# A change to a kernel

A Trainium2 kernel in raw Bass. Each change is traced through the code before it is run; then its result is given, and at the end why.

## The inputs

From the reference program:

~~~python
kernel_name = 'mk_xattn_seq_d2_seqx_r2_98df86'
~~~

The reference program's inputs, by name, type and shape:

~~~text
x: float32 [16, 256, 512]
ctx_1024: float32 [16, 256, 512]
mask_BxSxS2_bk0: bool [16, 256, 256]
L0_xattn_qn_w: float32 [512]
L0_xattn_qn_b: float32 [512]
L0_xattn_cn_w: float32 [512]
L0_xattn_cn_b: float32 [512]
L0_xattn_n2_w: float32 [512]
L0_xattn_n2_b: float32 [512]
L0_xattn_q_w: float32 [512, 512]
L0_xattn_kv_w: float32 [512, 1024]
L0_xattn_proj_w: float32 [512, 512]
L0_xattn_proj_b: float32 [512]
L0_xattn_fc1_w: float32 [512, 2048]
L0_xattn_fc1_b: float32 [2048]
L0_xattn_fc2_w: float32 [2048, 512]
L0_xattn_fc2_b: float32 [512]
L1_xattn_Wq1: float32 [16, 512, 32]
L1_xattn_Wk1: float32 [16, 512, 32]
L1_xattn_Wv1: float32 [16, 512, 32]
L1_xattn_Wq2: float32 [16, 512, 32]
L1_xattn_Wk2: float32 [16, 512, 32]
L1_xattn_Wv2: float32 [16, 512, 32]
L1_xattn_ln1_g: float32 [512]
L1_xattn_ln1_b: float32 [512]
L1_xattn_ln2_g: float32 [512]
L1_xattn_ln2_b: float32 [512]
L1_xattn_ln3_g: float32 [512]
L1_xattn_ln3_b: float32 [512]
L1_xattn_fc1_w: float32 [512, 512]
L1_xattn_fc1_b: float32 [512]
L1_xattn_fc2_w: float32 [512, 512]
L1_xattn_fc2_b: float32 [512]
~~~

## The kernel

This version passes the check below. Parts that the changes do not touch are left out, as marked.

~~~python
import math
from contextlib import ExitStack
import numpy as np
import concourse.bass as bass
from concourse import mybir
F32 = mybir.dt.float32
F32R = mybir.dt.float32r
BF16 = mybir.dt.bfloat16
I32 = mybir.dt.int32
U8 = mybir.dt.uint8
ALU = mybir.AluOpType
ACT = mybir.ActivationFunctionType
AX_X = mybir.AxisListType.X
P = 128
B, S, C = 16, 256, 512
H = 16
DH = C // H
KC = C // P
HC = P // DH
# ... lines 20 to 26 left out
UNITS = KC * TT * 2
# ... lines 28 to 59 left out
class Signals(dict):
# ... lines 61 to 66 left out
    def clear(self):
        self.nc.clear_and_free_semaphores(list(self.values()))
BASE = 16512
KB = 1024
SLOT = 16 * KB
# ... lines 72 to 74 left out
class Room:
    def __init__(self, nc, kind, start, size):
        self.nc, self.kind, self.at, self.end = nc, kind, start, start + size
        assert self.end <= ROOM_END
    def __call__(self, name, shape, dt=F32):
        t = self.nc.alloc_sbuf_tensor_at(f"{self.kind}_{name}", shape, dt, offset=BASE + self.at)
        self.at += (math.prod(shape[1:]) * SIZE[dt] + 31) // 32 * 32
        assert self.at <= self.end, (self.kind, name)
# ... lines 83 to 114 left out
def attention_phase(nc, kind, x_src, ctx_src, mask_src, dst, mats, vecs, common, last):
    masked_ctx, causal, cross = kind == "mask", kind == "causal", kind == "cross"
    lengths = not masked_ctx
# ... lines 118 to 127 left out
    def squares(b):
        return (causal and not (isinstance(b, int) and b == 0)
                or masked_ctx and not (isinstance(b, int) and b == 0)
                or cross and not (isinstance(b, int) and b <= 1))
# ... lines 132 to 138 left out
    if masked_ctx:
# ... lines 140 to 149 left out
        prob = r("prob", [P, 4, TT, S])
        V = r("v", [P, TT, H, DH])
        z32 = r("z32", [P, KC, S])
        probT = room(5 * SLOT, SLOT)("probT", [P, 8, 512])
# ... lines 154 to 173 left out
        raw = [probT[:, 0:4, :], probT[:, 4:8, :], prob[:].rearrange("p u t s -> p u (t s)"), stage[:]]
    else:
        xT = [rest(f"xT_{part}", [P, KC, S], F32R) for part in ("hi", "lo")]
        probT = rest("probT", [P, 8, 512])
        prob = rest("prob", [P, 4, TT, S])
# ... lines 179 to 207 left out
    if causal:
# ... lines 209 to 213 left out
        raw = [room(REST + at * KB, 8 * KB)(f"raw{i}", [P, KC, C])[:] for i, at in enumerate((44, 52, 36))]
# ... lines 215 to 240 left out
    where = dict(zip(
        {"mask": ("SC0", "SC1", "SC2", "SC3", "PT", "O", "W0", "W1"),
         "causal": ("SC0", "SC1", "W1", "O", "SC2", "SC3", "W0", "PT"),
         "cross": ("SC0", "SC1", "W0", "O", "SC2", "SC3", "W1", "PT")}[kind],
        banks(nc, kind, {
            "mask": ("scores0", "scores1", "scores2", "scores3", "probsT", "attended", "work0", "work1"),
            "causal": ("scores0", "scores1", "work1", "attended", "scores2", "scores3", "work0", "probsT"),
            "cross": ("scores0", "scores1", "work0", "attended", "scores2", "scores3", "work1", "probsT")}[kind])))
    SC = [where[f"SC{i}"] for i in range(HC)]
    PT, O, W0, W1 = where["PT"], where["O"], where["W0"], where["W1"]
    HALF = C // 2
    T_BANK = (W1, O) if causal else (SC[2], SC[3], SC[2], SC[3])
    def t_bank(b, k):
        if cross and isinstance(b, int) and b == 0:
            return W1 if k == 1 else W0
        if cross and k >= 2:
            return W1 if k == 3 else W0
        return T_BANK[k]
    def turned_rows(b, k):
        if squares(b):
            return t32[k // 2][:, k % 2] if masked_ctx else t32[k][:]
        return t_bank(b, k)[:].rearrange("p (c t) -> p c t", c=2)
    def project_bank(b, t):
        return SC[2 + t] if isinstance(b, int) and b == B else W1
# ... lines 265 to 271 stand in the diff
    def where_vecs():
        if masked_ctx:
            return [(wraw[:, i, :], v) for i, v in enumerate(vecs[0:4])]
        out = [(g_rep[:], vecs[0].partition_broadcast(P)), (b_rep[:], vecs[1].partition_broadcast(P))]
        if cross:
            out += [(f1b[:], vecs[2]), (f2b[:], vecs[3].partition_broadcast(P)),
                    (g3[:], vecs[4].partition_broadcast(P)), (b3[:], vecs[5].partition_broadcast(P))]
        return out
    NV = len(where_vecs()) + (2 if cross else 0)
    WIDTH = (P, S) if causal else (S, S)
    FROM = (0, P) if causal else (0, S)
    def sync(sp):
        def load_rows(b, first=False):
            if not first:
                if masked_ctx and (not isinstance(b, int) or b > 1):
                    hold(sp, s["rows_stored"], 2 * IT * (b - 1), s)
                else:
                    hold(sp, s["t_ps"], NP * b, s)
                if cross:
                    hold(sp, s["x_seen"], b, s)
# ... lines 292 to 299 left out
        def rows_by_quads(b):
            if not isinstance(b, int) or b > 2:
                hold(sp, s["t_ps"], NP * (b - 1) + 2, s)
            for t in range(TT):
                at = x_src[bass.ds(b, 1), t * P:(t + 1) * P]
                for q in range(QUADS):
                    sp.dma_start(x_quads[t][q * QUAD:(q + 1) * QUAD],
                                 at[:, :, q * P:(q + 1) * P].rearrange("o (a j) c -> j (o a) c", j=QUAD)
                                 ).then_inc(s["x_quads_loaded"], IT)
        def rows_to_see(b):
            hold(sp, s["x_seen"], b, s)
            if isinstance(b, int) and b <= 2:
# ... lines 312 to 397 left out
        def turn(b, prev=True, nxt=True, after=True, late=True):
# ... lines 399 to 424 left out
            elif after:
                load_rows(b + 2)
            if not cross and isinstance(b, int) and b == B:
# ... lines 428 to 434 left out
        yield from turn(0, prev=False, late=False)
# ... lines 436 to 443 left out
        yield from turn(B, nxt=False, after=False)
# ... lines 445 to 450 left out
    def gpsimd(pool):
# ... lines 452 to 488 left out
        def gain(b, k):
            hold(pool, s["t_ps"], NP * b + k + 1, s)
            at = 2 * (k // 2)
            for i in range(2):
                ch = 2 * (k % 2) + i
                ins = pool.tensor_scalar(t32[k // 2][:, k % 2, i, :], t32[k // 2][:, k % 2, i, :],
                                         wcol[:, at, ch:ch + 1], wcol[:, at + 1, ch:ch + 1], ALU.mult, ALU.add)
            ins.then_inc(s["t_act"], 1)
        def turned_hi(b, k):
            if k % 2 == 0 and not (isinstance(b, int) and b == 0):
# ... lines 499 to 518 left out
        def query0(b, c):
            n = KC * b + c + 1
            if c > 0 or not isinstance(b, int) or b > 0:
# ... lines 522 to 561 left out
        def turn(b, prev=True, cur=True, nxt=True):
            if masked_ctx:
                if nxt:
                    normalise(b + 1)
                elif cur:
# ... lines 567 to 665 left out
        yield from turn(0, prev=False)
# ... lines 667 to 670 left out
        if lengths:
# ... lines 672 to 674 left out
        yield from turn(B, cur=False, nxt=False)
# ... lines 676 to 678 left out
    def scalar(act):
        def matrix_hi(i, quarters=range(KC)):
            act.wait_ge(s[f"stage_loaded{i}"], IT)
            for k in quarters:
                act.activation(W[i][:, 0, k], raw[i][:, k], ACT.Copy, scale=-SCALE if i == 0 else 1.0
                               ).then_inc(s["w_hi_done"], 1)
        def turned(b, k):
            act.wait_ge(s["t_ps"], NP * b + k + 1)
            if masked_ctx:
                at = 2 * (k // 2)
                for i in range(2):
                    ch = 2 * (k % 2) + i
                    ins = act.activation(t32[k // 2][:, k % 2, i, :], turned_rows(b, k)[:, i], ACT.Identity,
                                         scale=wcol[:, at, ch:ch + 1], bias=wcol[:, at + 1, ch:ch + 1])
                ins.then_inc(s["t_act"], 1)
                return
            if causal and k == 1 and (not isinstance(b, int) or b > 0):
                act.wait_ge(s["v_ps"], 2 * b)
            to = (xT if k < 2 else cT)[0][:, 2 * (k % 2):2 * (k % 2) + 2, :]
            act.activation(to, turned_rows(b, k), ACT.Copy).then_inc(s["t_hi"], 1)
        def qk(b, c):
            n = KC * b + c + 1
            act.wait_ge(s["qk_ps"], n)
            if c >= 2 or not isinstance(b, int) or b > 0:
                act.wait_ge(s["s_ready"], n - 2)
            elif cross:
                act.wait_ge(last["s_ready"], KC * B + c - 1)
            G = QK_BANK
            act.activation(QK[:, c % 2, 1:3, :], G[:].rearrange("p (a s) -> p a s", a=2), ACT.Copy
                           ).then_inc(s["qk_hi"], 1)
        def values(b, h):
            act.wait_ge(s["v_ps"], 2 * b + h + 1)
            if not isinstance(b, int) or b > 0:
                act.wait_ge(s["av_done"], KC * b - (0 if h else 2))
            act.activation(V[:, :, h * H // 2:(h + 1) * H // 2, :],
                           V_BANK[:].rearrange("p (t h d) -> p t h d", t=TT, d=DH), ACT.Copy
                           ).then_inc(s["v_ready"], 1)
        def exps(b, u):
            act.wait_ge(s["masked"], UNITS * b + u + 1)
            c, h = u // HC, u % HC
            for qt in range(TT):
                w = WIDTH[qt]
                ins = act.activation(prob[:, u % 4, qt, 0:w], SC[h][:, FROM[qt]:FROM[qt] + w], ACT.Exp,
                                     bias=low[:, u % 4, qt:qt + 1], scale=-1.0,
                                     accum_out=sums[:, c // 2, qt, HC * (c % 2) + h:HC * (c % 2) + h + 1])
            ins.then_inc(s["exp_done"], 1)
        def copy(b, u):
            c = u // HC
            act.wait_ge(s["pt_ready"], UNITS * b + u + 1)
# ... lines 728 to 734 stand in the diff
        def attended(b, c, n=1):
            act.wait_ge(s["av_done"], KC * b + c + n)
            act.wait_ge(s["nan_done"], KC * b + c + n)
            for i in range(n):
                at = S * ((c + i) % 2)
                act.activation(OT[(c + i) % 2][:], O[:, at:at + S], ACT.Identity,
                               bias=nan0[:, (c + i) % KC:(c + i) % KC + 1]).then_inc(s["ot_done"], 1)
        def post_hi(b, p):
            if cross:
                act.wait_ge(s["post_ps"], 2 * (b - 1) + p + 1)
                for i in range(2):
                    ch = 2 * p + i
                    ins = act.activation(x2T[0][:, ch, :], POST_BANK[p][:, i * S:(i + 1) * S], ACT.Identity,
                                         scale=gb_col[:, 0, ch:ch + 1])
            else:
                act.wait_ge(s["z_done"], KC * (b - 1) + 2 * p + 3)
                if p == 0 and (not isinstance(b, int) or b > 1):
                    act.wait_ge(s["proj_ps"], TT * (b - 1))
                ins = act.activation(zT[0][:, 2 * p:2 * p + 2, :], z32[:, 2 * p:2 * p + 2, :], ACT.Copy)
            ins.then_inc(s["post_hi"], 1)
        def last_relu(b):
            for m in range(KC):
                act.wait_ge(s["f1_ps"], 2 * (b - 1) + m + 1)
                act.activation(h32[:, m, :], END_BANK[m][:, 0:S], ACT.Relu, bias=f1c[:, m:m + 1]
                               ).then_inc(s["f1_act"], 1)
        def relu(b, p):
            act.wait_ge(s["f1_ps"], 2 * (b - 1) + p + 1)
            act.wait_ge(s["bias_done"], 1)
            for i in range(2):
                m = 2 * p + i
                ins = act.activation(h32[:, m, :], (W0 if p else W1)[:, i * S:(i + 1) * S], ACT.Relu,
                                     bias=f1c[:, m:m + 1])
# ... lines 767 to 777 stand in the diff
                copy(b, 0)
                copy(b, 1)
                copy(b, 2)
            if prev:
                post_hi(b, 1)
            if not cur:
                yield ROOM
                yield ROOM
                return
            copy(b, 3)
            if prev:
                values(b, 1)
            if not nxt:
                yield ROOM
            for u in (4, 5, 6):
                exps(b, u)
            exps(b, 7)
            qk(b, 2)
            copy(b, 4)
            copy(b, 5)
# ... lines 798 to 802 left out
            if not prev:
                values(b, 1)
            if not nxt:
                yield ROOM
            for u in (8, 9, 10):
                exps(b, u)
            pair_kept(b, 0)
            exps(b, 11)
            qk(b, 3)
# ... lines 812 to 817 left out
            for u in (12, 13, 14):
                exps(b, u)
            exps(b, 15)
            if not prev:
                matrix_hi(3)
            if nxt:
                qk(b + 1, 0)
# ... lines 825 to 831 left out
            if nxt:
                values(b + 1, 0)
            else:
                yield ROOM
        def causal_turn(b, prev, cur, nxt):
# ... lines 837 to 839 left out
            if cur and prev:
                values(b, 0)
            if not cur:
                yield ROOM
            if cur:
                for u in (0, 1, 2):
                    exps(b, u)
            if cur and prev:
                attended(b, -2, 2)
            elif prev:
                attended(b, -1)
            if cur:
                exps(b, 3)
# ... lines 853 to 855 left out
                qk(b, 2)
# ... lines 857 to 862 left out
                for u in (4, 5, 6):
                    exps(b, u)
                exps(b, 7)
                if not nxt:
                    values(b, 1)
# ... lines 868 to 872 left out
                qk(b, 3)
# ... lines 874 to 878 left out
            elif cur:
                yield ROOM
            if cur:
# ... lines 882 to 889 left out
                exps(b, 8)
                if not nxt:
                    yield ROOM
                exps(b, 9)
                if nxt:
                    values(b, 1)
                exps(b, 10)
                attended(b, 0, 2)
                exps(b, 11)
# ... lines 899 to 905 left out
            if nxt:
                qk(b + 1, 0)
            if cur:
# ... lines 909 to 913 left out
                exps(b, 12)
                exps(b, 13)
                exps(b, 14)
                if not nxt:
                    attended(b, 2)
                exps(b, 15)
# ... lines 920 to 923 left out
            if cur and nxt:
                copy(b, 14)
                qk(b + 1, 1)
            elif cur:
# ... lines 928 to 930 left out
            copy(b, -1)
            attended(b, -1)
            post_hi(b, 0)
            post_hi(b, 1)
            last_relu(b)
        def cross_turn(b, prev, cur, nxt):
            if prev:
                copy(b, -1)
            if cur and prev:
                for u in (0, 1, 2):
                    exps(b, u)
            if prev:
                attended(b, -2, 2)
            if cur:
                exps(b, 3)
                qk(b, 2)
                copy(b, 0)
                copy(b, 1)
                copy(b, 2)
                values(b, 0)
# ... lines 951 to 964 stand in the diff
                values(b, 1)
            if prev:
                post_hi(b, 0)
                post_hi(b, 1)
            if cur:
                exps(b, 8)
                if nxt and not prev:
                    turned(b + 1, 2)
                exps(b, 9)
                if nxt and not prev:
                    turned(b + 1, 3)
                exps(b, 10)
                exps(b, 11)
                if prev:
                    values(b, 1)
                copy(b, 8)
            if prev:
                relu(b, 0)
            if cur:
# ... lines 984 to 993 left out
            if cur:
                if not prev:
                    copy(b, 11)
                exps(b, 12)
                exps(b, 13)
                exps(b, 14)
                if not nxt:
                    attended(b, 2)
                if nxt and not prev:
                    qk(b + 1, 0)
                exps(b, 15)
            if nxt and prev:
                qk(b + 1, 0)
# ... lines 1007 to 1011 left out
            if nxt:
                qk(b + 1, 1)
# ... lines 1014 to 1018 left out
        if masked_ctx:
# ... lines 1020 to 1032 left out
            qk(0, 0)
            exps(0, 0)
            values(0, 0)
            for u in (1, 2, 3):
                exps(0, u)
            qk(0, 1)
            yield OPENED
        if causal:
# ... lines 1041 to 1049 left out
            qk(0, 0)
            values(0, 0)
            qk(0, 1)
            yield OPENED
        if cross:
# ... lines 1055 to 1061 left out
            qk(0, 0)
            yield OPENING
            qk(0, 1)
            yield OPENING
            for u in (0, 1, 2):
                exps(0, u)
# ... lines 1068 to 1082 left out
    def vector(dve):
# ... lines 1084 to 1092 left out
        def turn_over(b, k):
# ... lines 1094 to 1101 left out
            if cross:
# ... lines 1103 to 1105 left out
                if isinstance(b, int) and b == 2:
# ... lines 1107 to 1120 left out
            if isinstance(b, int) and b == 0:
                dve.wait_ge(last["t_act"], KC * MLP_TURNS)
            elif not isinstance(b, int) or b > 1:
# ... lines 1124 to 1127 left out
        def front(b):
            dve.wait_ge(s["x_loaded"], IT * (b + 1))
            if masked_ctx and isinstance(b, int) and b == 0:
# ... lines 1131 to 1144 left out
            elif masked_ctx:
# ... lines 1146 to 1179 left out
        def cuts(b, c):
# ... lines 1181 to 1183 left out
            dve.tensor_scalar(cut[:, c % 2, :], PT[:, 0:S], 0.0, None, ALU.not_equal, ALU.add,
                              accum_out=lens[:, one]).then_inc(s["len_ready"], 1)
            dve.wait_ge(s["len_ready"], n)
# ... lines 1187 to 1191 left out
        def mask_floats(b):
            dve.wait_ge(s["m_loaded"], IT * (b + 1))
            if not isinstance(b, int) or b > 0:
                dve.wait_ge(s["masked"], UNITS * b)
# ... lines 1196 to 1199 left out
        def masks_and_minima(b, u):
# ... lines 1201 to 1205 left out
            if cross:
                dve.wait_ge(s["s_ready"], KC * b + c + 1)
                ins = dve.tensor_reduce(low[:, u % 4, :], SC[h][:].rearrange("p (t k) -> p t k", t=TT), AX_X,
                                        ALU.min)
            else:
                for qt in range(TT):
                    at = slice(FROM[qt], FROM[qt] + WIDTH[qt])
                    extra = tri[:, at] if causal else mask[:, qt, :]
                    ins = dve.tensor_tensor_reduce(SC[h][:, at], SC[h][:, at], extra, 1.0, F32_MAX, ALU.add,
                                                   ALU.min, low[:, u % 4, qt:qt + 1])
            ins.then_inc(s["masked"], 1)
        def over_sums(b, p):
            dve.wait_ge(s["exp_done"], UNITS * b + 2 * HC * (p + 1))
# ... lines 1219 to 1221 left out
        def normed(b, p):
            dve.wait_ge(s["z_ps"], 2 * b + p + 1)
            at = 2 * (p % 2)
            dve.tensor_tensor(z32[:, at:at + 2, :], OT[:].rearrange("p (c s) -> p c s", c=2),
                              O[:].rearrange("p (c s) -> p c s", c=2), ALU.mult).then_inc(s["z_done"], 2)
        def attended(b, c, n=1):
            dve.wait_ge(s["z_ps"], KC * b + c + n)
            c = c % KC
            some, at = slice(HC * (c % 2), HC * (c % 2 + n)), S * (c % 2)
            own = rs[:, :, some]
            chain.done(dve.reciprocal(own, sums[:, c // 2, :, some]))
            chain.wait()
            chain.done(dve.tensor_tensor(own, own, m_cur[:].unsqueeze(2).to_broadcast([P, TT, HC * n]), ALU.mult))
            chain.wait()
            dve.tensor_tensor(z[:, :, c * P:(c + n) * P].rearrange("p t (h d) -> p t h d", h=HC * n),
                              O[:, at:at + n * S].rearrange("p (t h d) -> p t h d", t=TT, h=HC * n),
                              own.unsqueeze(3).to_broadcast([P, TT, HC * n, DH]), ALU.mult).then_inc(s["z_done"], n)
# ... lines 1239 to 1245 left out
        def normed_rows(b, res=res):
            dve.wait_ge(s["lnrstd"], 2 * (b - 1) + 1)
            for t in range(TT):
                ins = dve.tensor_scalar(res[:, t], res[:, t], minus_mean[0][:, t:t + 1], rstd[0][:, t:t + 1],
                                        ALU.add, ALU.mult)
            ins.then_inc(s["res_done"], 1)
# ... lines 1252 to 1324 left out
        def mask_turn(b, prev, cur, nxt, after=True):
# ... lines 1326 to 1354 left out
            elif nxt:
# ... lines 1356 to 1360 left out
            elif nxt:
# ... lines 1362 to 1368 left out
            elif nxt:
# ... lines 1370 to 1392 left out
            elif nxt:
# ... lines 1394 to 1396 left out
        def causal_turn(b, prev, cur, nxt):
# ... lines 1398 to 1409 left out
            elif not cur:
# ... lines 1411 to 1413 left out
            elif prev:
# ... lines 1415 to 1480 left out
        def cross_turn(b, prev, cur, nxt, after):
            if cur and prev:
                minima(b, 0)
            if nxt and prev:
                front(b + 1)
            if cur and prev:
                cuts(b, 1)
                qk_lo(b, 2)
            if prev:
                attended(b, -2, 2)
            if cur and prev:
                rows_kept(b)
            if nxt and prev:
                rows_seen(b + 1)
            if prev:
                add_z(b)
            if cur and prev:
                minima(b, 1)
            if prev:
                row_stats()
# ... lines 1501 to 1512 stand in the diff
                turned(b + 1, 0)
            if prev:
                post_lo(b, 0)
                post_lo(b, 1)
            if cur:
                minima(b, 2, (2, 3))
            if nxt and prev:
                turned(b + 1, 1)
            if prev:
                chain.done(dve.tensor_copy(m0[:], keep[:, bass.ds((b - 1) * TT, TT)]))
                chain.wait()
            if nxt and not prev:
                turned(b + 1, 2)
                turned(b + 1, 3)
            if cur:
                cuts(b, 3)
            if not prev:
                shift_parts()
            if nxt and prev:
# ... lines 1532 to 1574 left out
        def last_sums():
            dve.wait_ge(s["exp_done"], UNITS * B)
            own = rs[:, :, HC:]
            chain.done(dve.reciprocal(own, sums[:, 1, :, HC:]))
            chain.wait()
            chain.done(dve.tensor_tensor(own, own, m_cur[:].unsqueeze(2).to_broadcast([P, TT, HC]), ALU.mult))
# ... lines 1581 to 1594 left out
        def cross_end(b):
# ... lines 1596 to 1631 left out
            for t in range(TT):
                dve.wait_ge(s["proj_ps"], TT * (b - 1) + t + 1)
                chain.done(dve.scalar_tensor_tensor(out=c_in[:, t], in0=SC[t][:], scalar=m0[:, t:t + 1],
# ... lines 1635 to 1648 left out
        def turn(b, prev=True, cur=True, nxt=True, after=True):
# ... lines 1650 to 1653 left out
            elif cross:
# ... lines 1655 to 1659 left out
        if masked_ctx:
            front(0)
            dve.wait_ge(s["columns_ps"], 1)
            dve.tensor_copy(wcol[:].rearrange("p v k -> p k v"),
                            PT[:, 0:4 * KC].rearrange("p (k v) -> p k v", k=KC)).then_inc(s["columns_ready"], 1)
# ... lines 1665 to 1734 left out
        yield from turn(0, prev=False)
# ... lines 1736 to 1745 left out
        yield from turn(B, cur=False, nxt=False)
        if cross:
            dve.sem_inc(common.s["past_cross"], 1)
    def tensor(pe):
        def turn_over(b, k):
            src = x_in if k < 2 else c_in
            if k % 2 == 0:
                if masked_ctx and k == 0 and isinstance(b, int) and b == 0:
                    pe.wait_ge(s["first_ready"], TT)
                elif masked_ctx:
                    pe.wait_ge(s["x_ready"], 4 * b + k + 2)
                elif k == 0:
# ... lines 1758 to 1767 left out
        def values(b, h, half, part=None):
            t = half
            ins = product(pe, V_BANK[:, t * HALF:(t + 1) * HALF],
                          lambda k, a: cT[a][:, k, t * P:(t + 1) * P],
                          lambda k, c: W[2][:, c, k, h * HALF:(h + 1) * HALF], part)
            if half and part != 0:
                ins.then_inc(s["v_ps"], 1)
# ... lines 1775 to 1777 left out
        def keys(b, c, half=None):
            ins = product(pe, QK_BANK[:, S:2 * S], lambda k, a: W[1][:, a, k, c * P:(c + 1) * P],
                          lambda k, p: cT[p][:, k, :], half)
            if half != 0:
                ins.then_inc(s["qk_ps"], 1)
        def energies0(b, c):
            n = KC * b + c + 1
            pe.wait_ge(s["e0_in"], n)
            if c > 0:
                turned_free(b, c - 1)
            elif not isinstance(b, int) or b > 0:
                turned_free(b - 1, KC - 1)
            if c == 1 and isinstance(b, int) and b == 0:
                pe.wait_ge(s["len_ready"], 1)
            for n, (a, p) in enumerate(PASSES):
                ins = pe.matmul(PT[:, 0:S], Q0[:, a, :], QK[:, c % 2, 2 + p, :], start=(n == 0), stop=(n == 2))
            ins.then_inc(s["e0_ps"], 1)
        def scores(b, c):
            n = KC * b + c + 1
            r = c % 2
            pe.wait_ge(s["qk_lo"], n)
            if lengths:
# ... lines 1800 to 1806 stand in the diff
                    for h in range(HC):
                        own = slice(h * DH, (h + 1) * DH)
                        ins = pe.matmul(SC[h][:, at], QK[own, r, 1 - a, qt * P:(qt + 1) * P],
                                        QK[own, r, 2 + p, 0:WIDTH[qt]], start=(m == 0),
                                        stop=(masked_ctx and m == 2))
                if lengths:
                    for h in range(HC):
                        own = slice(h * DH, (h + 1) * DH)
                        ins = pe.matmul(SC[h][:, at], ones[own, :], cut[own, r, 0:WIDTH[qt]],
                                        start=False, stop=True)
            ins.then_inc(s["s_ready"], 1)
        def turn_probs(b, u):
# ... lines 1819 to 1834 stand in the diff
        def attend(b, c, n=1):
            pe.wait_ge(s["z_done"], KC * b + c + 1)
            for c in range(c, c + n):
                pe.wait_ge(s["copied"], UNITS * b + HC * (c + 1))
                if c % 2 == 0:
                    pe.wait_ge(s["v_ready"], 2 * b + 1 + c // 2)
                at = S * (c % 2)
                for kt in range(TT):
                    q0 = P if causal and kt else 0
                    for h in range(HC):
                        ins = pe.matmul(O[h * DH:(h + 1) * DH, at + q0:at + S], V[:, kt, HC * (c % KC) + h, :],
                                        probT[:, (HC * c + h) % 8, kt * S:kt * S + S - q0],
                                        start=(kt == 0), stop=(kt == 1))
                ins.then_inc(s["av_done"], 1)
        def attended(b, c, n=1):
            pe.wait_ge(s["ot_done"], KC * b + c + n)
            for i in range(n):
                for qt in range(TT):
                    at = S * (c % 2) + (n * qt + i) * P
                    ins = pe.transpose(O[:, at:at + P], OT[(c + i) % 2][:, qt * P:(qt + 1) * P], ident[:])
            ins.then_inc(s["z_ps"], n)
        def turn_sums(b, p):
            pe.wait_ge(s["rs_done"], 2 * b + p + 1)
            pe.wait_ge(s["ot_done"], 2 * b + p + 1)
            for i in range(2):
                for qt in range(TT):
                    ins = pe.transpose(O[:, i * S + qt * P:i * S + (qt + 1) * P],
                                       rs32[:, qt, HC * i:HC * (i + 1)].rearrange("p h d -> p (h d)"), ident[:])
# ... lines 1863 to 1891 left out
        def cross_end(b):
# ... lines 1893 to 1912 left out
            for t in range(TT):
                for k in range(KC):
                    if t == 0:
                        pe.wait_ge(s["f1_lo"], 2 * (b - 1) + k + 1)
                    for n, (a, p) in enumerate(PASSES):
                        ins = pe.matmul(SC[t][:], hT[a][:, k, t * P:(t + 1) * P], W[4][:, p, k, :],
# ... lines 1919 to 1935 left out
        def scores_taken(b, u):
            pe.wait_ge(s["exp_done"], UNITS * b + u + 1)
        def mask_end(b):
            attend(b, -2, 2)
            yield ROOM
            pe.wait_ge(s["post_lo"], 2 * b - 1)
            project(b, 0, 0)
            turn_sums(b, -1)
            project(b, 1, 0)
            pe.wait_ge(s["post_lo"], 2 * b)
            project(b, 0, 1)
            project(b, 1, 1)
        def mask_turn(b, prev, cur, nxt):
            if prev:
                scores(b, 0)
                attend(b, -2, 2)
                pe.wait_ge(s["qk_lo"], KC * b + 1)
                queries(b, 1)
                keys(b, 1)
            turn_probs(b, 0)
# ... lines 1956 to 1962 stand in the diff
            if prev:
                values(b, 1, 1)
            turn_probs(b, 3)
            scores(b, 1)
            pe.wait_ge(s["qk_lo"], KC * b + 2)
            queries(b, 2)
            keys(b, 2)
            turn_probs(b, 4)
            turn_probs(b, 5)
            if prev:
# ... lines 1973 to 1979 stand in the diff
                yield ROOM
            if prev:
                project(b, 0, 1)
            else:
                values(b, 1, 1)
            turn_probs(b, 7)
            if not nxt:
                yield ROOM
            scores(b, 2)
            attend(b, 0, 2)
            pe.wait_ge(s["qk_lo"], KC * b + 3)
            queries(b, 3).then_inc(s["x_left"], 1)
            keys(b, 3)
# ... lines 1993 to 1999 stand in the diff
                yield ROOM
            if prev:
                pe.wait_ge(s["proj_read"], TT * (b - 1) + 2)
                project(b, 1, 0)
                project(b, 1, 1)
            turn_probs(b, 11)
            if not nxt:
                yield ROOM
            scores(b, 3)
            if nxt and prev:
                pe.wait_ge(s["qk_lo"], KC * (b + 1))
                pe.wait_ge(s["t_lo"], NP * (b + 1) + 2)
                queries(b + 1, 0)
                pe.wait_ge(s["t_lo"], NP * (b + 2))
                keys(b + 1, 0)
            elif nxt:
                pe.wait_ge(s["qk_lo"], KC * (b + 1))
                pe.wait_ge(s["t_lo"], NP * (b + 1) + 2)
                queries(b + 1, 0)
            turn_probs(b, 12)
            turn_probs(b, 13)
            if nxt and not prev:
                pe.wait_ge(s["t_lo"], NP * (b + 2))
                keys(b + 1, 0)
            if nxt:
                if prev:
                    pe.wait_ge(s["proj_read"], TT * b + 1)
# ... lines 2027 to 2033 stand in the diff
            else:
                yield ROOM
            turn_probs(b, 15)
        def causal_turn(b, prev, cur, nxt):
            if prev:
                turn_probs(b, -1)
            if cur:
                scores(b, 0)
            else:
                yield ROOM
            if cur and prev:
                attend(b, -2, 2)
            if not cur:
                attend(b, -1)
                yield ROOM
                yield ROOM
                attended(b, -1)
                return
            pe.wait_ge(s["qk_lo"], KC * b + 2)
            queries(b, 2)
            turn_probs(b, 0)
            energies0(b, 1)
            keys(b, 2, 0)
            turn_probs(b, 1)
# ... lines 2058 to 2064 stand in the diff
            turn_probs(b, 3)
            scores(b, 1)
            if not nxt:
# ... lines 2068 to 2083 stand in the diff
            else:
                yield ROOM
            turn_probs(b, 7)
            if not nxt:
                yield ROOM
            scores(b, 2)
            attend(b, 0, 2)
            if nxt:
                pe.wait_ge(s["t_lo"], NP * (b + 1) + 1)
                pe.wait_ge(s["qk_lo"], KC * (b + 1))
                queries(b + 1, 0, 0)
            energies0(b, 3)
            if nxt:
                pe.wait_ge(s["t_lo"], NP * (b + 2))
                queries(b + 1, 0, 1)
            else:
                yield ROOM
                yield ROOM
            turn_probs(b, 8)
            if nxt:
# ... lines 2104 to 2110 stand in the diff
            else:
                yield ROOM
            turn_probs(b, 11)
            scores(b, 3)
            if not nxt:
                attend(b, 2)
            if nxt:
                pe.wait_ge(s["qk_lo"], KC * (b + 1) + 1)
                queries(b + 1, 1)
# ... lines 2120 to 2138 stand in the diff
                values(b + 1, 0, 1)
        def cross_turn(b, prev, cur, nxt):
            if prev:
                turn_probs(b, -1)
                scores(b, 0)
                attend(b, -2, 2)
                pe.wait_ge(s["qk_lo"], KC * b + 2)
                queries(b, 2)
                keys(b, 2)
                turn_probs(b, 0)
            if cur and prev:
                energies0(b, 1)
                pe.wait_ge(s["proj_read"], TT * (b - 1) + 1)
                values(b, 0, 0)
                turn_probs(b, 1)
# ... lines 2154 to 2160 stand in the diff
            if cur:
                scores(b, 1)
                pe.wait_ge(s["qk_lo"], KC * b + 3)
                queries(b, 3)
                keys(b, 3)
                turn_probs(b, 4)
            if cur:
                energies0(b, 2)
                turn_probs(b, 5)
            if nxt and not prev:
                scores_taken(b, 6)
# ... lines 2172 to 2182 stand in the diff
                pe.wait_ge(s["t_lo"], NP * (b + 1) + 2)
                scores(b, 2)
                pe.wait_ge(s["v_ready"], 2 * b + 2)
                turn_over(b + 1, 2)
# ... lines 2187 to 2194 stand in the diff
                    pe.wait_ge(s["qk_lo"], KC * (b + 1))
                else:
                    pe.wait_ge(s["f1_lo"], 2 * (b - 1))
                post_turn(b - 1, 0)
                pe.wait_ge(s["z_done"], KC * b + 1)
                post_turn(b - 1, 1)
            if cur:
                energies0(b, 3)
                if prev:
                    values(b, 1, 1)
            if prev:
                feed1(b, 0, (0,))
            if cur:
                if not prev:
                    pe.wait_ge(last["z_done"], KC * B + 1)
                attend(b, 0, 2)
                turn_probs(b, 8)
            if prev:
                feed1(b, 0, (1,))
# ... lines 2214 to 2220 stand in the diff
                feed1(b, 1, (0,))
                attended(b, 0, 2)
                feed1(b, 1, (1,))
            else:
                attended(b, 0, 2)
                pe.wait_ge(s["t_lo"], NP * (b + 2))
                shift_through()
            if cur:
                turn_probs(b, 11)
                scores(b, 3)
                if not nxt:
                    attend(b, 2)
            if nxt:
                if prev:
                    pe.wait_ge(s["f1_act"], 2 * (b - 1) + 1)
                    pe.wait_ge(s["t_lo"], NP * (b + 1) + 2)
                else:
                    pe.wait_ge(s["bias_done"], 1)
                queries(b + 1, 0)
                if prev:
                    pe.wait_ge(s["t_lo"], NP * (b + 2))
                keys(b + 1, 0)
            if cur:
                turn_probs(b, 12)
            if prev:
                pe.wait_ge(s["f1_lo"], 2 * b)
                feed2(b, 0)
            else:
                pe.wait_ge(s["bias_done"], 1)
            if cur:
                if not nxt:
                    attended(b, 2)
                turn_probs(b, 13)
            if nxt:
                pe.wait_ge(s["qk_lo"], KC * (b + 1) + 1)
                queries(b + 1, 1)
                energies0(b + 1, 0)
# ... lines 2258 to 2267 stand in the diff
                turn_probs(b, 14)
            if nxt and prev:
                keys(b + 1, 1)
            elif nxt:
                keys(b + 1, 1, 1)
        def turn(b, prev, cur, nxt):
            if cross and not cur:
                cross_end(b)
            elif cross:
                cross_turn(b, prev, cur, nxt)
            elif masked_ctx and not cur:
                yield from mask_end(b)
            else:
                yield from (mask_turn if masked_ctx else causal_turn)(b, prev, cur, nxt)
        def first_queries():
            first_product(QK_BANK[:, 0:S], 0, lambda k, a: W[0][:, a, k, 0:P], lambda k, p: xT[p][:, k, :], 0)
        def first_keys():
            first_product(QK_BANK[:, S:2 * S], 1, lambda k, a: W[1][:, a, k, 0:P], lambda k, p: cT[p][:, k, :],
                          NP - 2).then_inc(s["qk_ps"], 1)
        def first_values():
            pe.wait_ge(s["w_lo_done"], 3 * KC)
            values(0, 0, 0)
            values(0, 0, 1)
        if masked_ctx:
            pe.wait_ge(s["pool_setup"], 1)
            pe.wait_ge(s["vec_loaded"], IT * NV)
            for k in range(KC):
                for q in range(QUADS):
                    ins = pe.matmul(PT[q * QUAD:(q + 1) * QUAD, 4 * k:4 * k + 4],
# ... lines 2297 to 2308 left out
            values(0, 0, 0)
            scores(0, 0)
            values(0, 0, 1)
            queries(0, 1)
            keys(0, 1)
            yield OPENED
        if causal:
# ... lines 2316 to 2323 left out
            keys(0, 1)
            yield OPENED
        if cross:
            pe.wait_ge(last["v_ready"], 2 * B)
# ... lines 2328 to 2344 left out
            keys(0, 0)
# ... lines 2346 to 2349 left out
            pe.wait_ge(last["copied"], UNITS * (B - 1) + 12)
            energies0(0, 0)
            keys(0, 1, 0)
            yield OPENING
            keys(0, 1, 1)
            pe.wait_ge(s["len_ready"], 1)
            yield OPENING
            pe.wait_ge(last["exp_done"], UNITS * B)
            pe.wait_ge(last["copied"], UNITS * B - 2)
# ... lines 2359 to 2363 left out
            keys(0, 2)
            turn_probs(0, 0)
            pe.wait_ge(last["copied"], UNITS * B)
            energies0(0, 1)
            pe.wait_ge(s["w_lo_done"], 3 * KC)
            values(0, 0, 0)
# ... lines 2370 to 2385 left out
def mlp_phase(nc, x_src, dst, normed, w1, w2, n_w, n_b, b1, b2, common, last):
# ... lines 2387 to 2410 left out
    for n, bank in enumerate(banks(nc, "mlp", ("acc2", "acc3", "turned0", "turned1", "acc0", "acc1", "f1_0", "f1_1"))):
# ... lines 2412 to 2424 left out
    def sync(sp):
# ... lines 2426 to 2429 left out
        def normed_rows(b):
            hold(sp, s["xn_ready"], NT * (b + 1), s)
            sp.dma_start(n_t[bass.ds(b, 1)].rearrange("o p t c -> p (o t) c"), xn[:]).then_inc(s["xn_kept"], IT)
            hold(sp, s["t_ps"], KC * b, s)
            hold(sp, s["xn_kept"], IT * b, s)
            for q in range(QUADS):
                sp.dma_start(by_quad[q * QUAD:(q + 1) * QUAD],
                             n_q[bass.ds(b, 1), :, q * P:(q + 1) * P].rearrange("o (a j) f -> j (o a) f", j=QUAD)
                             ).then_inc(s["quads_loaded"], IT)
# ... lines 2439 to 2457 left out
        def turn(b, last=False):
            if not last:
# ... lines 2460 to 2463 left out
                if isinstance(b, int) and b == 0:
                    sp.wait_ge(s["w_lo"], 8)
                normed_rows(b + 1)
# ... lines 2467 to 2497 left out
    def scalar(act):
        def matrix_hi(i, quarters=range(4)):
            act.wait_ge(s[f"stage_loaded{i % 2}"], IT * (i // 2 + 1))
            for k in quarters:
                act.activation(part_of(0, i)[:, k, :], stage[:, i % 2, k, :], ACT.Copy).then_inc(s["w_hi"], 1)
# ... lines 2503 to 2561 left out
    def vector(dve):
# ... lines 2563 to 2574 left out
        def apply(b):
            dve.wait_ge(s["rstd_ready"], b + 1)
            if not isinstance(b, int) or b > 1:
                dve.wait_ge(s["xn_kept"], IT * (b - 1))
            elif b == 1:
# ... lines 2580 to 2675 left out
    def tensor(pe):
# ... lines 2677 to 2695 left out
        def down(b, m, first=False):
# ... lines 2697 to 2699 left out
            for t in range(NT):
                if first and m == 0:
                    if t == 0:
                        pe.wait_ge(last["copied"], HC * KC * B)
                    elif t == 1:
# ... lines 2705 to 2712 left out
                elif t == NT - 1:
# ... lines 2714 to 2748 left out
def two_layers(nc, a, out):
# ... lines 2750 to 2758 left out
    normed = nc.dram_tensor("normed_rows", [B, S, C], F32).ap()
# ... lines 2760 to 2821 left out
~~~

## The check

Each version is built for the chip and then run in the instruction-level simulator with its race detector on. The run must end, and the outputs must be finite and agree with the reference within bounds. A version can fail by a data race, a semaphore race, a deadlock, NaN or inf, wrong values, a read of memory that it has not written, or a refusal by the build. The simulator fills memory that was never written with NaN and refuses most reads of bytes that still belong to an earlier tile. The race detector takes semaphore waits and drains, with what follows from them, as order. Queue order serves between TensorE's matmuls and transposes, except in the row-tile case below; on another engine it does not order a compute instruction's write after an earlier compute instruction's read, whatever the distance. It also counts as data races, when nothing orders them, two engines on one PSUM bank and 32-partition quadrant, reads included; two matmuls from different row tiles of one tiling mode into one bank and quadrant; and two Pool instructions in which different Q7 cores both read or both write the same 16 partitions, the cores being counted from each operand's start partition. A wait on an engine's compute instruction covers its earlier compute instructions. Most reads of SBUF or PSUM bytes last written under another tensor's name are refused, padding included.

## Change 1, to the kernel above

~~~diff
--- before.py
+++ after.py
@@ -265,7 +265,11 @@
     QK_BANK = W1 if cross else W0
     V_BANK = W0 if cross else W1
     POST_BANK = (W1, O) if cross else (SC[2], O)
-    PT_BANK = (SC[0], SC[1], PT, PT)
+    def shared(b):
+        return isinstance(b, int) and (b == B - 1 or cross and b == 0)
+    def probs_bank(b, u):
+        h = u % HC
+        return PT if h == 3 or h == 2 and shared(b) else SC[h]
     END_BANK = (W0, PT, SC[2], SC[3])
     s = Signals(nc, kind)
     stored = common.s[f"{kind}_stored"]
@@ -728,7 +732,7 @@
             if u % HC == 0 and (c >= 2 or not isinstance(b, int) or b > 0):
                 act.wait_ge(s["av_done"], KC * b + c - 1)
             n = sum(WIDTH)
-            act.activation(probT[:, u % 8, 0:n], PT_BANK[u % HC][:, 0:n], ACT.Copy).then_inc(s["copied"], 1)
+            act.activation(probT[:, u % 8, 0:n], probs_bank(b, u)[:, 0:n], ACT.Copy).then_inc(s["copied"], 1)
         def pair_kept(b, p):
             act.wait_ge(s["av_done"], KC * b + 2 * p + 2)
             act.activation(OT[:], O[:], ACT.Copy).then_inc(s["ot_done"], 1)
@@ -767,11 +771,12 @@
             ins.then_inc(s["f1_act"], 1)
         def mask_turn(b, prev, cur, nxt):
             if cur and prev:
-                for u in (0, 1, 2):
-                    exps(b, u)
+                exps(b, 0)
+                exps(b, 1)
             if prev:
                 pair_kept(b, -1)
             if cur and prev:
+                exps(b, 2)
                 exps(b, 3)
                 qk(b, 1)
             if cur:
@@ -951,14 +956,24 @@
                 copy(b, 3)
                 for u in (4, 5, 6):
                     exps(b, u)
-                exps(b, 7)
-                qk(b, 3)
-                copy(b, 4)
-                copy(b, 5)
+                if not prev:
+                    exps(b, 7)
+                    qk(b, 3)
+                    copy(b, 4)
+                    copy(b, 5)
+                else:
+                    copy(b, 4)
+                    exps(b, 7)
+                    copy(b, 5)
+                    copy(b, 6)
+                    qk(b, 3)
             if nxt:
                 turned(b + 1, 0)
+            if cur and prev:
+                copy(b, 7)
+            if nxt:
                 turned(b + 1, 1)
-            if cur:
+            if cur and not prev:
                 copy(b, 6)
                 copy(b, 7)
             if not prev:
@@ -1501,12 +1516,13 @@
                 ln_var(b, 0)
             if cur:
                 cuts(b, 2)
+            if prev:
+                normed_rows(b)
+            if cur:
                 qk_lo(b, 3)
             if nxt and not prev:
                 turned(b + 1, 0)
                 turned(b + 1, 1)
-            if prev:
-                normed_rows(b)
             if cur:
                 minima(b, 2, (0, 1))
             if nxt and prev:
@@ -1800,7 +1816,7 @@
                 pe.wait_ge(s["cut_ready"], n)
             if c > 0 or not isinstance(b, int) or b > 0:
                 pe.wait_ge(s["exp_done"], UNITS * b + HC * c)
-                pe.wait_ge(s["copied"], UNITS * b + HC * c - 2)
+                pe.wait_ge(s["copied"], UNITS * b + HC * c - 1)
             for qt in range(TT):
                 at = slice(FROM[qt], FROM[qt] + WIDTH[qt])
                 for m, (a, p) in enumerate(PASSES):
@@ -1819,16 +1835,23 @@
             n = UNITS * b + u + 1
             h = u % HC
             pe.wait_ge(s["exp_done"], n)
-            if h == 3:
+            own = isinstance(b, int) and b == B if u < 0 else shared(b)
+            if h == (2 if own else 3):
+                probs_free(b, u // HC)
+            if h == 3 and (own or cross and u < 0):
                 pe.wait_ge(s["copied"], n - 1)
             at = 0
             for kt in range(TT):
                 for qt in range(TT):
                     if kt * P < WIDTH[qt]:
-                        ins = pe.transpose(PT_BANK[h][:, at:at + P], prob[:, u % 4, qt, kt * P:(kt + 1) * P],
+                        ins = pe.transpose(probs_bank(b, u)[:, at:at + P], prob[:, u % 4, qt, kt * P:(kt + 1) * P],
                                            ident[:])
                         at += P
             ins.then_inc(s["pt_ready"], 1)
+        def probs_free(b, c):
+            turned_free(b, c)
+            if lengths and not (isinstance(b, int) and KC * b + c + 1 >= KC * B):
+                pe.wait_ge(s["len_ready"], KC * b + c + 2)
         def turned_free(b, c):
             if c > 0 or not isinstance(b, int) or b > 0:
                 pe.wait_ge(s["copied"], UNITS * b + HC * c)
@@ -1956,7 +1979,6 @@
             turn_probs(b, 1)
             if prev:
                 turn_sums(b, -1)
-            turned_free(b, 0)
             turn_probs(b, 2)
             pe.wait_ge(s["v_ready"], 2 * b + 1)
             values(b, 1, 0)
@@ -1973,7 +1995,6 @@
                 pe.wait_ge(s["post_lo"], 2 * b)
                 pe.wait_ge(s["v_ready"], 2 * b + 2)
                 project(b, 0, 0)
-            turned_free(b, 1)
             turn_probs(b, 6)
             if not nxt:
                 scores_taken(b, 7)
@@ -1993,7 +2014,6 @@
             turn_probs(b, 8)
             turn_probs(b, 9)
             turn_sums(b, 0)
-            turned_free(b, 2)
             turn_probs(b, 10)
             if not nxt:
                 scores_taken(b, 11)
@@ -2027,7 +2047,6 @@
                 else:
                     pe.wait_ge(s["v_ready"], 2 * b + 2)
                 values(b + 1, 0, 0)
-            turned_free(b, 3)
             turn_probs(b, 14)
             if nxt:
                 values(b + 1, 0, 1)
@@ -2058,7 +2077,6 @@
             if prev:
                 attended(b, -2, 2)
             keys(b, 2, 1)
-            pe.wait_ge(s["len_ready"], KC * b + 2)
             turn_probs(b, 2)
             pe.wait_ge(s["v_ready"], 2 * b + 1)
             values(b, 1, 0)
@@ -2068,16 +2086,18 @@
                 values(b, 1, 1)
             pe.wait_ge(s["qk_lo"], KC * b + 3)
             queries(b, 3)
+            if nxt:
+                keys(b, 3, 0)
             energies0(b, 2)
             turn_probs(b, 4)
-            keys(b, 3, 0)
+            keys(b, 3, 1 if nxt else 0)
             turn_probs(b, 5)
-            keys(b, 3, 1)
+            if not nxt:
+                keys(b, 3, 1)
             if nxt:
                 values(b, 1, 1, 0)
             else:
                 yield ROOM
-            pe.wait_ge(s["len_ready"], KC * b + 3)
             turn_probs(b, 6)
             if nxt:
                 values(b, 1, 1, 1)
@@ -2104,7 +2124,6 @@
                 keys(b + 1, 0)
             turn_probs(b, 9)
             attended(b, 0, 2)
-            pe.wait_ge(s["len_ready"], KC * b + 4)
             turn_probs(b, 10)
             if nxt:
                 values(b + 1, 0, 0)
@@ -2120,19 +2139,16 @@
             else:
                 yield ROOM
             if nxt:
+                keys(b + 1, 1, 0)
                 energies0(b + 1, 0)
             turn_probs(b, 12)
             if nxt:
-                keys(b + 1, 1, 0)
+                keys(b + 1, 1, 1)
             else:
                 yield ROOM
             turn_probs(b, 13)
             if not nxt:
                 attended(b, 2)
-            if nxt:
-                keys(b + 1, 1, 1)
-                pe.wait_ge(s["len_ready"], KC * (b + 1) + 1)
-            else:
                 yield ROOM
             turn_probs(b, 14)
             if nxt:
@@ -2154,7 +2170,6 @@
             if prev:
                 attended(b, -2, 2)
             if cur:
-                pe.wait_ge(s["len_ready"], KC * b + 2)
                 turn_probs(b, 2)
                 values(b, 0, 1)
                 turn_probs(b, 3)
@@ -2172,11 +2187,14 @@
                 turn_over(b + 1, 0)
                 scores_taken(b, 7)
                 turn_over(b + 1, 1)
-            if cur:
+            if cur and not prev:
                 pe.wait_ge(s["v_ready"], 2 * b + 1)
                 values(b, 1, 0)
-                pe.wait_ge(s["len_ready"], KC * b + 3)
                 turn_probs(b, 6)
+            elif cur:
+                turn_probs(b, 6)
+                pe.wait_ge(s["v_ready"], 2 * b + 1)
+                values(b, 1, 0)
             if cur and not prev:
                 values(b, 1, 1)
                 turn_probs(b, 7)
@@ -2187,8 +2205,8 @@
                 pe.wait_ge(s["qk_lo"], KC * (b + 1))
                 turn_over(b + 1, 3)
             elif cur:
+                turn_probs(b, 7)
                 scores(b, 2)
-                turn_probs(b, 7)
             if prev:
                 pe.wait_ge(s["res_done"], b)
                 if cur:
@@ -2214,7 +2232,6 @@
             if cur:
                 turn_probs(b, 9)
             if cur:
-                pe.wait_ge(s["len_ready"], KC * b + 4)
                 turn_probs(b, 10)
             pe.wait_ge(s["v_ready"], 2 * b + 2)
             if prev:
@@ -2258,10 +2275,6 @@
             if prev:
                 pe.wait_ge(s["proj_read"], TT * (b - 1) + 2)
                 feed2(b, 1)
-            if nxt:
-                pe.wait_ge(s["len_ready"], KC * (b + 1) + 1)
-            elif cur:
-                turned_free(b, 3)
             if nxt and not prev:
                 keys(b + 1, 1, 0)
             if cur:
~~~

### Trace

1. Hunks in order.
- 265: `PT_BANK` becomes `probs_bank(b, u)`. Head 3 uses PT. Head 2 uses SC[2], or PT where `shared(b)` holds (integer b = B-1, or cross with b = 0).
- 728: `copy` reads `probs_bank`.
- 767: mask ScalarE issues `exps(b, 2)` after `pair_kept(b, -1)`.
- 951: cross ScalarE in turns with prev runs copy 4, exps 7, copy 5, copy 6, qk 3, turned 0, copy 7, turned 1.
- 1501: cross VectorE runs `normed_rows` before `qk_lo(b, 3)`.
- 1800: `scores` waits for copied -1 where it was -2.
- 1819: `turn_probs` takes over the PT waits through `probs_free`.
- 1956 to 2027: mask drops four `turned_free`.
- 2058 to 2120: causal drops `len_ready` waits and moves key halves.
- 2154 to 2258: cross drops `len_ready` waits, and moves turn 6 ahead of `values(b, 1, 0)` and turn 7 ahead of `scores(b, 2)`.

2. Does the reader use the bank that the writer used? Both call `probs_bank(b, u)`. For u = -1, `-1 % 4` is 3, so both give PT whatever b is. For u = 14 both take `shared(b)` in the same turn, provided that TensorE and ScalarE both give the last turn an integer b. The loop headers are left out, but `b == B` tests elsewhere need integers at the end. The printed copies agree with the printed transposes.

3. SC[2] as a target. Unit 6 of a middle turn: `pe.wait_ge(s["exp_done"], n)` with n = 16b+7 orders the transpose after ScalarE's exp read of SC[2]. That exp itself waited for `masked`, so VectorE is done with the bank too. The copy waits for `pt_ready` 16b+7.
The next writer of SC[2] is `scores(b, 2)`: it waits for exp_done 16b+8 and copied 16b+7, which is units 0 to 6 copied. SC[0], SC[1] and SC[2] are free, and SC[3] holds no probabilities. The count -1 is exactly the one needed, closing the bank conflict that -2 would have left.

4. Could the stronger wait hang? `scores(b, c)` needs the transpose of unit 4c-2 issued earlier on TensorE.
- Mask: scores 1, 2 and 3 follow turns 3, 7 and 11, and turn 15 ends the previous turn.
- Causal: the same, with `turn_probs(b, -1)` before `scores(b, 0)`.
- Cross: scores 1 follows turn 3. In b = 0 scores 2 follows turn 7, and in later turns the diff now puts `turn_probs(b, 7)` first. Scores 3 follows turn 11.
The old head-3 transpose already waited for copied n-1, so unit 4c-2's copy was already required there. No new cycle appears.

5. PT, head 3 alone. For u = 7, `probs_free(b, 1)` waits for copied 16b+4, so unit 3 has left PT, and in causal and cross for `len_ready` 4b+3, the read of PT by `cuts(b, 2)`. `energies0(b, 2)` is issued before turn 7 in both kinds. After that, `energies0(b, 3)` waits through `turned_free(b, 2)` for copied 16b+8, unit 7. For u = -1: copied 16b-4 and `len_ready` 4b+1, whose `energies0(b, 0)` stood in the previous turn. For u = 15 as -1 nothing else of that group lies in PT except in a shared turn.

6. Shared turns. At u = 2, b = 0, cross, h = 2 takes `probs_free(0, 0)`: `len_ready` 2. Unit 3 waits for copied 3. At u = 14, b = 0: copied 12 and `len_ready` 5, which is `cuts(1, 0)`. Unit 15 comes as (1, -1): own is false, so `probs_free(1, -1)` runs, and `cross and u < 0` adds copied 31-16 = 15, unit 14 out of PT. In mask and causal, b = B gives own, so copied n-1 is waited for. At b = B-1, c = 3 the condition 4(B-1)+4 >= 4B skips a cut that never comes. Going from B-2 to B-1, unit 2's `probs_free` waits for copied 16b, so unit -1 is out. These counts close.

7. Other users of SC[2]. `project_bank` uses it only for b = B, and turn B-1 is shared, so its last access is an exp as before. Cross transposes of b = 1 into SC[2] follow `scores_taken(0, 6)` in shared turn 0. Mask's first-turn transposes precede its scores. The next phase's names over the same bank start during or after turn B-1, also shared. No new conflict is printed.

8. Yields in causal's last turn. The old not-nxt path yielded once after turn 12 and once before turn 14. The diff keeps `yield ROOM` under `if not nxt: attended(b, 2)`. Cross opening's `energies0(0, 0)` and its `pe.wait_ge(s["len_ready"], 1)` still fall ahead of causal's turn 14, which is what protects PT there.

9. Key halves. With nxt the calls are part 0 then `1 if nxt` = part 1. Without it they are 0 then 1. Each pair increments `qk_ps` once. `keys(b + 1, 1, 0)` then `keys(b + 1, 1, 1)` likewise. `energies0` between them writes PT, another bank, so no accumulation group is cut.

10. Cross ScalarE order. `copy(b, 4)` now precedes `exps(b, 7)`. Turn 4 needs exp 5 and `keys(b, 3)`, which waits for `qk_lo` of chunk 2; neither needs exp 7. Copy 5 needs `energies0(b, 2)`, fed by chunk 2. Copy 6 needs exp 7's predecessor only. Copy 7 needs `cuts(b, 2)` and `values(b, 1, 0)`, whose `v_ready` 2b+1 was given by the earlier `values(b, 0)`. prob slots: exps 8 to 11 follow copies 4 to 7, each of which waited for its `pt_ready`. The wait `qk(b, 3)` on s_ready 4b+2 is scores 1, already issued.

11. Mask: `pair_kept(b, -1)` waits for av_done 4b, from `attend(b, -2, 2)`, which needs copies of the previous turn and `z_done`, not exp 2. Moving exp 2 past it closes no loop.

12. `normed_rows` before `qk_lo(b, 3)`: could `lnrstd` depend on `qk_lo(b, 3)`? `ln_var(b, 0)` comes earlier on VectorE. The engine raising `lnrstd` and its place relative to `query0(b, 3)` are left out. If Pool served the latter first there would be a cycle, but no printed line shows it.

13. The count changes, bank ownership and the removed waits all have replacements. The riskiest new access is head 2's transpose into SC[2], closed by exp_done n before and `copied ... - 1` in `scores` after. The remaining doubt is the hidden order behind `lnrstd`. The forecast is a pass.

Verdict before the run: it passes the check (chance of passing: 82 in 100).

### Result

The version passed the check.

## Why change 1 passed

A near version failed with a data race:

~~~text
PsumBankConflict: PSUM bank conflict (core 0): PE WRITE(causal_probsT) and the earlier DVE READ(causal_probsT) both use PSUM bank 7, partitions 0-31, and nothing orders them: the earlier instruction is DVE instruction #3686 and engine PE is only synchronized with DVE instructions through #3684.
[cut]
~~~

From that version to this one:

~~~diff
--- before.py
+++ after.py
@@ -1836,7 +1836,8 @@
             h = u % HC
             pe.wait_ge(s["exp_done"], n)
-            if h == (2 if shared(b) else 3):
+            own = isinstance(b, int) and b == B if u < 0 else shared(b)
+            if h == (2 if own else 3):
                 probs_free(b, u // HC)
-            if h == 3 and (shared(b) or u < 0 and (cross or isinstance(b, int) and b == B)):
+            if h == 3 and (own or cross and u < 0):
                 pe.wait_ge(s["copied"], n - 1)
             at = 0
~~~

The easiest place to break is unit -1 of turn B-1 = 15. It is the last unit of turn 14, which is not shared, but it is transposed in a turn where `shared(15)` is true.

In the near version, `h == (2 if shared(b) else 3)` picks head 2 there. Unit -1 has head 3, so it skips `probs_free`, and its only PT guard is copied 239. That orders ScalarE copies. It does not order the VectorE read of PT in `cuts(15, 0)`, which follows the previous turn's `energies0(b + 1, 0)`. The message shows that kind of pair: PE write and DVE read of `causal_probsT`, bank 7. The message does not name the turn, but in causal this is the only unit at which the repair adds a wait.

Here `own` is false for u = -1 and b = 15, so `probs_free(15, -1)` runs and waits for copied 236 and `len_ready` 61, the increment made by that read. Its exemption does not apply: 60 >= 64 is false. The original kernel had `pe.wait_ge(s["len_ready"], KC * (b + 1) + 1)` before `turn_probs(b, 14)`, ahead of unit -1 of the next turn in the TensorE queue.

The deciding rule is in the check and the message, and the Trainium skill's PSUM page agrees: a TensorE write and a VectorE read of one bank and quadrant must be ordered.

On a chip. No chip run of this version is shown, and a pass in the simulator leaves that open.

The trace in hindsight. The forecast was right. Step 5 decided it, with `len_ready` 4b+1 for u = -1. Neither it nor step 6 evaluated `own` for u = -1 at b = B-1, where the near version broke.

Step 10 is false twice. "Turn 4 needs exp 5": exp_done 16b+5 is reached by unit 4. "Copy 6 needs exp 7's predecessor only": its transpose is queued behind turn 5, and at B-1 `probs_free` adds copied 16b+4 and `len_ready` 4b+3.

Step 6 says "In mask and causal, `b = B` gives own, so copied n-1 is waited for": the printed `mask_end` issues no `turn_probs`, so this holds for causal alone.

Step 8's claim about the cross opening rests on unprinted interleaving, and step 12 on the left-out source of `lnrstd`. The simulator pass settles both doubts for the simulator.

To carry over. When a wait is chosen by a per-turn bank layout, evaluate the condition for a unit carried over from the previous turn, at both edges of the special turn. Check that a wait on one reader's count also covers the other engine that reads that PSUM bank.
